# A change to a kernel

A Trainium2 kernel in Tile for eight cores. Each change is traced through the code before it is run; then its result is given, and at the end why.

## The inputs

From the reference program:

~~~python
kernel_name = 'mk_prb_d1_jaxref_r8_3ebd5c'
~~~

The reference program's inputs, by name, type and shape, before any split over the cores:

~~~text
L0_attn_hidden_states: bfloat16 [16, 512, 128]
L0_attn_Wq: bfloat16 [128, 128]
L0_attn_bq: bfloat16 [128]
L0_attn_Wk: bfloat16 [128, 128]
L0_attn_bk: bfloat16 [128]
L0_attn_Wv: bfloat16 [128, 128]
L0_attn_bv: bfloat16 [128]
L0_attn_Wo: bfloat16 [128, 128]
L0_attn_bo: bfloat16 [128]
L0_attn_rel_k: bfloat16 [41, 8]
L0_attn_rel_v: bfloat16 [41, 8]
L0_ffn_g1: bfloat16 [128]
L0_ffn_g2: bfloat16 [128]
L0_ffn_Wq: bfloat16 [128, 128]
L0_ffn_Wkc: bfloat16 [32, 128]
L0_ffn_Wvc: bfloat16 [32, 128]
L0_ffn_Wo: bfloat16 [128, 128]
L0_ffn_Wr: bfloat16 [8, 128]
L0_ffn_expert_bias: bfloat16 [8]
L0_ffn_sW1: bfloat16 [128, 128]
L0_ffn_sW2: bfloat16 [128, 128]
L0_ffn_sW3: bfloat16 [128, 128]
L0_ffn_eW1: bfloat16 [8, 128, 128]
L0_ffn_eW2: bfloat16 [8, 128, 128]
L0_ffn_eW3: bfloat16 [8, 128, 128]
~~~

## The kernel

This version passes the check below.

~~~python
import numpy as np
import ml_dtypes
import concourse.tile as tile
import concourse.bass as bass
from concourse import mybir
F32 = mybir.dt.float32
F32R = mybir.dt.float32r
BF = mybir.dt.bfloat16
AF = mybir.ActivationFunctionType
OP = mybir.AluOpType
AX = mybir.AxisListType
BIG = 1e30
def input_shard_spec():
    return {"L0_attn_hidden_states": (("core_a", "core_b", "hbm"), None, None)}
def _consts():
    c = {}
    c["ident"] = np.eye(128)
    sel = np.zeros((128, 16, 32)); mr0 = np.zeros((128, 16, 32))
    for o in range(128):
        sel[o, o // 8, o % 8] = 1
        mr0[o, o // 8, 8:24] = 1
    c["sel"] = sel.reshape(128, 512); c["mr0"] = mr0.reshape(128, 512)
    ind = np.zeros((4, 32, 512)); mq = np.zeros((4, 32, 512))
    kk = np.arange(512)
    mq[:, :8] = 1 / np.sqrt(8.0)
    for i in range(16):
        ind[:, 8 + i] = kk < 32 * i - 19
        mq[:, 8 + i] = (kk // 32 == i) / np.sqrt(8.0)
    ind[:, 24] = 1
    c["ind"] = ind.reshape(128, 512); c["mq"] = mq.reshape(128, 512)
    ohk = np.zeros((128, 70))
    for x in range(70):
        ohk[np.clip(x - 50, -20, 20) + 20, x] += 1
        ohk[40, x] -= 1
    c["ohk"] = ohk
    ohv = np.zeros((128, 512))
    for m in range(275):
        ohv[np.clip(m - 127, -20, 20) + 20, m] += 1
        ohv[40, m] -= 1
    for m in range(148):
        ohv[np.clip(m - 147, -20, 20) + 20, 275 + m] += 1
        ohv[0, 275 + m] -= 1
    c["ohv"] = ohv
    mbd = np.zeros((4, 4, 8, 32)); seli = np.zeros((4, 4, 8, 4, 32))
    for j in range(4):
        mbd[:, j, :, 3 - j::4] = 1
    for i in range(4):
        for d in range(8):
            seli[i, :, d, i, d] = 1
    c["mbd"] = mbd.reshape(128, 32); c["seli"] = seli.reshape(128, 128)
    return c
def kernel(tc, ins, outs):
    nc = tc.nc
    V, A, G, T = nc.vector, nc.scalar, nc.gpsimd, nc.tensor
    def full(t):
        return t[tuple(slice(None) for _ in t.shape)]
    A_ = lambda n: full(ins["L0_attn_" + n])
    F_ = lambda n: full(ins["L0_ffn_" + n])
    x = A_("hidden_states")
    cs = _consts()
    names = ["ident", "sel", "mr0", "ind", "ohk", "ohv", "mbd", "seli"]
    offs, w = {}, 0
    for n in names:
        offs[n] = (w, cs[n].shape[1]); w += cs[n].shape[1]
    cb_d = nc.inline_tensor(np.concatenate([cs[n] for n in names], 1).astype(ml_dtypes.bfloat16), name="cb")
    cf_d = nc.inline_tensor(np.concatenate([cs["ident"], cs["mq"]], 1).astype(np.float32), name="cf")
    rows_d = nc.inline_tensor(np.concatenate([np.full((1, 1024), -198.0), np.ones((1, 4096))], 1).astype(ml_dtypes.bfloat16), name="rows")
    from contextlib import ExitStack
    RT32 = float(np.sqrt(32.0))
    with ExitStack() as es:
        P1 = es.enter_context(tc.sbuf_pool(name="p1", bufs=1))
        PA = es.enter_context(tc.sbuf_pool(name="pa", bufs=2))
        DP = es.enter_context(tc.tile_pool(name="dp", bufs=1, space=bass.MemoryType.DRAM))
        cur, kept = {}, {}
        def once(pool, shape, dt, name, **k):
            if name not in kept:
                kept[name] = pool.tile(shape, dt, name=name, **k)
            return kept[name]
        def ring(shape, dt=F32, name="S"):
            return cur["ps"].tile(shape, dt, name=name, tag="S", bufs=cur["nS"])
        def misc(shape, dt=F32, name="M"):
            return cur["ps"].tile(shape, dt, name=name, tag="M", bufs=cur["nM"])
        def avb(shape, name):
            return cur["ps"].tile(shape, F32, name=name, tag="AV", bufs=1)
        def mm(out, lhsT, rhs, start, stop=True, **k):
            T.matmul(out, lhsT=lhsT, rhs=rhs, start=start, stop=stop, skip_group_check=True, **k)
        cur.update(ps=es.enter_context(tc.psum_pool(name="ps", bufs=1)), nS=2, nM=3)
        X = P1.tile([128, 8, 128], BF, name="X")
        for b in range(2):
            (nc.scalar if b else nc.sync).dma_start(out=X[:, 4 * b:4 * b + 4, :], in_=x[b].rearrange("(q p) e -> p q e", p=128))
        CF = P1.tile([128, 640], F32, name="CF")
        CB = P1.tile([128, w], BF, name="CB")
        C = {n: CB[:, offs[n][0]:offs[n][0] + offs[n][1]] for n in names}
        ID, IDF, MQ = C["ident"], CF[:, 0:128], CF[:, 128:640]
        def load(ap, shape, name, eng=nc.sync):
            t = P1.tile(shape, BF, name=name)
            eng.dma_start(out=t[:], in_=ap)
            return t
        nc.scalar.dma_start(out=CF[:], in_=cf_d[:, :])
        nc.scalar.dma_start(out=CB[:], in_=cb_d[:, :])
        fWq = load(F_("Wq"), [128, 128], "fWq")
        fWkc = load(F_("Wkc"), [32, 128], "fWkc")
        g12 = P1.tile([128, 2], BF, name="g12")
        nc.sync.dma_start(out=g12[:, 0:1], in_=F_("g1").unsqueeze(1))
        fWvc = load(F_("Wvc"), [32, 128], "fWvc")
        fWo = load(F_("Wo"), [128, 128], "fWo")
        aWq = load(A_("Wq"), [128, 128], "aWq")
        aWk = load(A_("Wk"), [128, 128], "aWk")
        aWv = load(A_("Wv"), [128, 128], "aWv")
        cols = P1.tile([128, 4], BF, name="cols")
        rk, rv = A_("rel_k"), A_("rel_v")
        rkt, rvt = rk.tensor, rv.tensor
        nc.sync.dma_start(out=cols[:, 2:3], in_=bass.AP(rkt, 0, [[0, 16], [1, 8], [1, 1]]))
        nc.sync.dma_start(out=cols[:, 3:4], in_=bass.AP(rkt, 320, [[0, 16], [1, 8], [1, 1]]))
        nc.sync.dma_start(out=cols[:, 0:1], in_=A_("bq").unsqueeze(1))
        nc.sync.dma_start(out=cols[:, 1:2], in_=A_("bk").unsqueeze(1))
        rk41 = load(rk, [41, 8], "rk41")
        rv41 = load(rv, [41, 8], "rv41")
        bvb = P1.tile([128, 128], BF, name="bvb")
        nc.sync.dma_start(out=bvb[:], in_=A_("bv").partition_broadcast(128))
        rvb = P1.tile([128, 2, 8], BF, name="rvb")
        nc.sync.dma_start(out=rvb[:], in_=bass.AP(rvt, 0, [[0, 128], [320, 2], [1, 8]]))
        aWo = load(A_("Wo"), [128, 128], "aWo")
        bob = P1.tile([128, 128], BF, name="bob")
        nc.sync.dma_start(out=bob[:], in_=A_("bo").partition_broadcast(128))
        nc.sync.dma_start(out=g12[:, 1:2], in_=F_("g2").unsqueeze(1))
        fWr = load(F_("Wr"), [8, 128], "fWr")
        ebb = P1.tile([128, 8], BF, name="ebb")
        nc.sync.dma_start(out=ebb[:], in_=F_("expert_bias").partition_broadcast(128))
        Wn = {}
        for n in ("1", "3", "2"):
            t = P1.tile([128, 9, 128], BF, name="Wn" + n)
            nc.sync.dma_start(out=t[:, 0:8, :], in_=F_("eW" + n).rearrange("e f d -> f e d"))
            nc.sync.dma_start(out=t[:, 8, :], in_=F_("sW" + n))
            Wn[n] = t
        Qs = P1.tile([97, 4, 1024], BF, name="Qs", tag="u2")
        Ks = P1.tile([97, 1024], BF, name="Ks")
        wsrc = P1.tile([128, 512], BF, name="wsrc")
        V.memset(wsrc[:], 0.0)
        nc.gpsimd.dma_start(out=Ks[96:97, :], in_=rows_d[:, 0:1024])
        nc.gpsimd.dma_start(out=Qs[96:97, :, :].rearrange("p a b -> p (a b)"), in_=rows_d[:, 1024:5120])
        def warm(n, rhs):
            pj = ring([128, 512])
            for _ in range(n):
                mm(pj[:], wsrc[:, 0:128], rhs, True)
        warm(28, wsrc[:])
        neg = P1.tile([128, 16], F32, name="neg")
        G.memset(neg[:], -0.5)
        wup = P1.tile([128, 1], F32, name="wup")
        A.activation(out=wup[:], in_=neg[:, 0:1], func=AF.Exp)
        zf = P1.tile([128, 128], F32, name="zf")
        G.memset(zf[:], 0.0)
        G.memset(zf[:, 64:96], 1.0)
        VF = P1.tile([128, 2, 8, 128], F32R, name="VF", tag="u1")
        V.tensor_copy(out=VF[:, 0], in_=zf[:].unsqueeze(1).to_broadcast([128, 8, 128]))
        for s in range(4):
            V.tensor_copy(out=VF[:, 1, :, 32 * s:32 * s + 32],
                          in_=(zf[:, 64:96] if s == 3 else zf[:, 0:32]).unsqueeze(1).to_broadcast([128, 8, 32]))
        rkrep = P1.tile([41, 4, 32], BF, name="rkrep")
        TB = P1.tile([128, 4, 70], BF, name="TB")
        rwt = [P1.tile([128, 4, 4, 101], BF, name=f"rw{i}") for i in range(2)]
        NRS = 3
        rst = [P1.tile([128, 16 * 288 + 96], BF, name=f"rs{i}") for i in range(NRS)]
        st = P1.tile([128, 8, 6], F32, name="st")
        mv = P1.tile([128, 8, 2], F32, name="mv")
        vv = P1.tile([128, 2, 2, 4], F32, name="vv")
        nmr = P1.tile([128, 8], F32, name="nmr")
        xnb = P1.tile([128, 8, 128], BF, name="xnb", tag="xnb")
        nx = P1.tile([128, 8, 128], F32, name="nx")
        g12f = P1.tile([128, 2], F32, name="g12f")
        V.tensor_copy(out=g12f[:, 0:1], in_=g12[:, 0:1])
        nh = P1.tile([128, 1024], BF, name="nh")
        nl = P1.tile([128, 1024], BF, name="nl")
        xnT = P1.tile([128, 1024], BF, name="xnT")
        for b in range(2):
            sl, cl = slice(4 * b, 4 * b + 4), slice(512 * b, 512 * b + 512)
            for t in range(4 * b, 4 * b + 4):
                V.bn_stats(out=st[:, t, :], in_=X[:, t, :])
            for t in range(4 * b, 4 * b + 4):
                V.bn_aggr(out=mv[:, t, :], in_=st[:, t, :])
            V.tensor_scalar(out=vv[:, b, 0, :], in0=mv[:, sl, 1], scalar1=1e-5, scalar2=None, op0=OP.add)
            V.tensor_scalar(out=vv[:, b, 1, :], in0=mv[:, sl, 1], scalar1=1.0 + 1e-6, scalar2=1e-11, op0=OP.mult, op1=OP.add)
            vf = vv[:, b].rearrange("p a b -> p (a b)")
            pw0 = G.tensor_tensor(out=vf, in0=vf, in1=neg[:, 0:8], op=OP.pow)
            V.scalar_tensor_tensor(out=nmr[:, sl], in0=mv[:, sl, 0], scalar=-1.0, in1=vv[:, b, 0, :], op0=OP.mult, op1=OP.mult)
            ptr = misc([128, 4, 128])
            for t in range(4):
                V.tensor_scalar(out=nx[:, 4 * b + t, :], in0=X[:, 4 * b + t, :], scalar1=mv[:, 4 * b + t, 0:1],
                                scalar2=vv[:, b, 1, t:t + 1], op0=OP.subtract, op1=OP.mult)
                T.transpose(ptr[:, t, :], nx[:, 4 * b + t, :], IDF)
            A.activation(out=nh[:, cl], in_=ptr[:].rearrange("p a b -> p (a b)"), func=AF.Identity, scale=g12f[:, 0:1])
            V.scalar_tensor_tensor(out=nl[:, cl], in0=ptr[:].rearrange("p a b -> p (a b)"), scalar=g12f[:, 0:1], in1=nh[:, cl],
                                   op0=OP.mult, op1=OP.subtract)
        ptw = misc([128, 8, 128], BF)
        T.transpose(ptw[:, 0, :], fWq[:], ID)
        T.transpose(ptw[:, 1, 0:32], fWkc[:], ID[0:32, 0:32])
        T.transpose(ptw[:, 2, 0:32], fWvc[:], ID[0:32, 0:32])
        WqTr = P1.tile([128, 4, 3, 32], BF, name="WqTr")
        WkTr = P1.tile([128, 3, 32], BF, name="WkTr")
        WvfT = P1.tile([128, 32], BF, name="WvfT")
        V.tensor_copy(out=WkTr[:], in_=ptw[:, 1, 0:32].unsqueeze(1).to_broadcast([128, 3, 32]))
        V.tensor_copy(out=WqTr[:], in_=ptw[:, 0, :].rearrange("p (h d) -> p h d", h=4).unsqueeze(2).to_broadcast([128, 4, 3, 32]))
        V.tensor_copy(out=WvfT[:], in_=ptw[:, 2, 0:32])
        def fproj(b, h):
            cl = slice(512 * b, 512 * b + 512)
            wt = WkTr[:] if h < 0 else WqTr[:, h]
            dst = Ks[:, cl] if h < 0 else Qs[:, h, cl]
            lo = 32 if h < 0 else 64
            pq = misc([96, 512])
            mm(pq[:], wt.rearrange("p a b -> p (a b)"), nh[:, cl], True, False)
            mm(pq[:], wt.rearrange("p a b -> p (a b)"), nl[:, cl], False)
            A.copy(out=dst[0:96], in_=pq[:])
            V.tensor_tensor(out=dst[lo:lo + 32], in0=pq[lo:lo + 32], in1=dst[lo:lo + 32], op=OP.subtract)
        def fvals(b):
            pv = misc([128, 4, 32])
            for t in range(4):
                cl = slice(512 * b + t * 128, 512 * b + t * 128 + 128)
                mm(pv[:, t, :], nh[:, cl], WvfT[:], t == 0, False)
                mm(pv[:, t, :], nl[:, cl], WvfT[:], False)
            V.tensor_copy(out=VF[:, 0, 4 * b:4 * b + 4, 0:32], in_=pv[:])
            V.tensor_copy(out=VF[:, 1, 4 * b:4 * b + 4, 32:64], in_=pv[:])
        for h in (-1, 0, 1):
            fproj(0, h)
        fvals(0)
        WT = {n: P1.tile([128, 9, 128], BF, name="WT" + n) for n in ("1", "3", "2")}
        WofT = P1.tile([128, 128], F32, name="WofT")
        WrT = P1.tile([128, 8], BF, name="WrT")
        WvT = P1.tile([128, 128], BF, name="WvT")
        WoT = P1.tile([128, 128], BF, name="WoT")
        SELQ = P1.tile([128, 512], BF, name="SELQ")
        D = P1.tile([128, 1], F32, name="D")
        bqk = P1.tile([128, 8], F32, name="bqk")
        WqTx = P1.tile([128, 512], BF, name="WqTx")
        WkTx = P1.tile([128, 512], BF, name="WkTx")
        Qn = P1.tile([128, 2, 4, 512], BF, name="Qn")
        Kn = P1.tile([128, 2, 4, 512], BF, name="Kn")
        MT = P1.tile([128, 128 * 8], BF, name="MT")
        MR = P1.tile([128, 160], BF, name="MR")
        ML = P1.tile([128, 160], BF, name="ML")
        Va = P1.tile([128, 16, 17, 16], BF, name="Va")
        BV = P1.tile([128, 2, 16, 8], F32, name="BV")
        xn = nx
        RS = {}
        def late_memsets():
            with tc.issue_after(pw0.ins):
                late_memsets_()
        def late_memsets_():
            G.memset(rkrep[:], 0.0)
            G.memset(TB[:], 0.0)
            for i in range(2):
                G.memset(rwt[i][:], 0.0)
            for i in range(2):
                G.memset(cpad[i][:], 0.0)
            G.memset(rst[0][:], 0.0)
            G.memset(Va[:], 0.0)
            G.memset(Va[:, :, 0:16, 8:9], 1.0)
            for i in range(1, NRS):
                G.memset(rst[i][:], 0.0)
            for t in range(8):
                G.tensor_scalar(out=xn[:, t, :], in0=X[:, t, :], scalar1=mv[:, t, 0:1], scalar2=vv[:, t // 4, 0, t % 4:t % 4 + 1],
                                op0=OP.subtract, op1=OP.mult)
        def xnt(b):
            ptb = misc([128, 4, 128], BF)
            for t in range(4 * b, 4 * b + 4):
                A.activation(out=xnb[:, t, :], in_=X[:, t, :], func=AF.Identity, scale=vv[:, b, 0, t % 4:t % 4 + 1], bias=nmr[:, t:t + 1])
                T.transpose(ptb[:, t % 4, :], xnb[:, t, :], ID)
            A.copy(out=xnT[:, 512 * b:512 * b + 512], in_=ptb[:].rearrange("p a b -> p (a b)"))
        def selw():
            cf = P1.tile([128, 2], F32, name="cf_")
            V.tensor_copy(out=cf[:], in_=cols[:, 2:4])
            V.tensor_tensor(out=D[:], in0=cf[:, 0:1], in1=cf[:, 1:2], op=OP.subtract)
            V.scalar_tensor_tensor(out=SELQ[:], in0=C["mr0"], scalar=D[:], in1=C["sel"], op0=OP.mult, op1=OP.add)
            pwk = misc([128, 512])
            mm(pwk[:], aWk[:], C["sel"], True)
            A.copy(out=WkTx[:], in_=pwk[:])
            pwq = misc([128, 512])
            mm(pwq[:], aWq[:], SELQ[:], True)
            A.copy(out=WqTx[:], in_=pwq[:])
        def selb():
            pb = misc([128, 16])
            for hg in range(4):
                mm(pb[:, hg:hg + 1], SELQ[:, hg * 128:hg * 128 + 128], cols[:, 0:1], hg == 0)
            for hg in range(4):
                mm(pb[:, 4 + hg:5 + hg], C["sel"][:, hg * 128:hg * 128 + 128], cols[:, 1:2], False, False)
                mm(pb[:, 4 + hg:5 + hg], C["sel"][:, hg * 128:hg * 128 + 128], cols[:, 3:4], False)
            V.tensor_copy(out=bqk[:], in_=pb[:, 0:8])
        def qk(b, hg, k):
            pq = misc([128, 512])
            mm(pq[:], (WkTx if k else WqTx)[:, hg * 128:hg * 128 + 128], xnT[:, b * 512:b * 512 + 512], True)
            if k:
                V.scalar_tensor_tensor(out=Kn[:, b, hg, :], in0=pq[:], scalar=bqk[:, 4 + hg:5 + hg], in1=C["ind"], op0=OP.add, op1=OP.add)
            else:
                V.scalar_tensor_tensor(out=Qn[:, b, hg, :], in0=pq[:], scalar=bqk[:, hg:hg + 1], in1=MQ, op0=OP.add, op1=OP.mult)
        def reltabs():
            V.tensor_copy(out=rkrep[:, :, 0:8], in_=rk41[:].unsqueeze(1).to_broadcast([41, 4, 8]))
            pt_ = misc([128, 70])
            mm(pt_[:], rkrep[:].rearrange("p a b -> p (a b)"), C["ohk"][0:41, :], True)
            for g in range(4):
                V.tensor_copy(out=TB[32 * g:32 * g + 32, g, :], in_=pt_[32 * g:32 * g + 32, :])
            pf_ = misc([128, 4, 8])
            for m in range(4):
                mm(pf_[:, m, :], C["ohv"][0:41, m * 128:m * 128 + 128], rv41[:], m == 0)
            ft = P1.tile([128, 4, 8], BF, name="ft")
            V.tensor_copy(out=ft[:], in_=pf_[:])
            fd = DP.tile([512, 8], BF, name="fd")
            nc.sync.dma_start(out=fd[:].rearrange("(m p) d -> p m d", p=128), in_=ft[:])
            fdt = fd[:].tensor
            nc.sync.dma_start(out=MT[:], in_=bass.AP(fdt, 0, [[8, 128], [1, 1024]]))
            nc.sync.dma_start(out=MR[:], in_=bass.AP(fdt, 128 * 8, [[8, 128], [1, 160]]))
            nc.sync.dma_start(out=ML[:], in_=bass.AP(fdt, 275 * 8, [[8, 128], [1, 160]]))
        def wts1():
            p_ = misc([128, 4, 128], BF)
            T.transpose(p_[:, 0, :], aWv[:], ID)
            T.transpose(p_[:, 1, :], fWo[:], ID)
            T.transpose(p_[:, 2, :], aWo[:], ID)
            T.transpose(p_[:, 3, 0:8], fWr[:], ID[0:8, 0:8])
            V.tensor_copy(out=WvT[:], in_=p_[:, 0, :])
            V.tensor_copy(out=WofT[:], in_=p_[:, 1, :])
            V.tensor_copy(out=WoT[:], in_=p_[:, 2, :])
            V.tensor_copy(out=WrT[:], in_=p_[:, 3, 0:8])
            for v in range(2):
                V.tensor_tensor(out=BV[:, v], in0=bvb[:].rearrange("p (h d) -> p h d", d=8),
                                in1=rvb[:, v, :].unsqueeze(1).to_broadcast([128, 16, 8]), op=OP.add)
        def vals(b):
            pvv = misc([128, 4, 128])
            for t in range(4):
                mm(pvv[:, t, :], xnT[:, (4 * b + t) * 128:(4 * b + t) * 128 + 128], WvT[:], t == 0)
            for v in range(2):
                V.tensor_tensor(out=Va[:, 8 * b + v:8 * b + 8:2, 0:16, 0:8], in0=pvv[:].rearrange("p t (h d) -> p t h d", d=8),
                                in1=BV[:, v].unsqueeze(1).to_broadcast([128, 4, 16, 8]), op=OP.add)
        def near(b, hg, qt):
            u = 4 * b + hg
            rw = rwt[u % 2]
            pr_ = misc([128, 280])
            mm(pr_[:], Qn[:, b, hg, qt * 128:qt * 128 + 128], TB[:].rearrange("p a b -> p (a b)"), True)
            (A.copy if u < 2 else V.tensor_copy)(out=rw[:, qt, :, 0:70], in_=pr_[:].rearrange("p (a b) -> p a b", a=4))
            if qt == 3:
                rd = once(DP, [128, 1616], BF, f"rd{u}")
                nc.sync.dma_start(out=rd[:], in_=rw[:].rearrange("p a b c -> p (a b c)"))
                rs = RS[u] = rst[u % NRS]
                rsv = rs[:, 0:16 * 288].rearrange("p (a c) -> p a c", c=288)
                for i in range(4):
                    src = bass.AP(rd[:].tensor, 32 * i * 1616 + 31, [[1615, 32], [101, 16], [1, 70]])
                    nc.sync.dma_start(out=rsv[32 * i:32 * i + 32, :, 96 + 32 * i + 13:96 + 32 * i + 83], in_=src)
        def moew(n, lo, hi):
            pa = misc([128, 8, 128], BF)
            for e in range(lo, hi):
                T.transpose(pa[:, e - lo, :], Wn[n][:, e, :], ID)
            A.copy(out=WT[n][:, lo:hi, :], in_=pa[:, 0:hi - lo, :])
        from functools import partial as F
        qcs, cms = {}, {}
        cpad = [P1.tile([128, 4, 4, 32], BF, name=f"cpad{i}") for i in range(2)]
        subs = {}
        def sub_a(u, g):
            b, hg = u // 4, u % 4
            if g == 0:
                cms[u] = PA.tile([128, 4, 4], F32, name="cm")
            s = subs[u, g] = misc([128, 4, 96])
            for qt in range(4):
                q0 = qt * 128
                lo = min(max(q0 - 32, 0), 320)
                mm(s[:, qt, :], Qn[32 * g:32 * g + 32, b, hg, q0:q0 + 128], Kn[32 * g:32 * g + 32, b, hg, lo:lo + 192:2], qt == 0, False)
        def sub_b(u, g):
            rs, s = RS[u], subs[u, g]
            for qt in range(4):
                q0 = qt * 128
                lo = min(max(q0 - 32, 0), 320)
                k0, k1 = max(q0 - 32, 0), min(q0 + 160, 512)
                base = (qt * 4 + g) * 288 + 96 + k0 - q0 + 32
                mm(s[:, qt, (k0 - lo) // 2:(k1 - lo) // 2], ID, rs[:, base:base + k1 - k0:2], False)
            V.tensor_reduce(out=cms[u][:, :, g], in_=s[:], axis=AX.X, op=OP.max)
        def set_c(u, off):
            b, hg = u // 4, u % 4
            cp = cpad[u % 2]
            V.tensor_scalar(out=cp[:, :, :, 24], in0=cms[u][:], scalar1=-1.0, scalar2=-off, op0=OP.mult, op1=OP.add)
            pc_ = misc([128, 4, 128])
            for qt in range(4):
                mm(pc_[:, qt, :], cp[:, qt].rearrange("p a b -> p (a b)"), ID, qt == 0)
            qc = qcs[u] = PA.tile([128, 512], BF, name="qc")
            V.tensor_tensor(out=qc[:], in0=pc_[:].rearrange("p a b -> p (a b)"), in1=Qn[:, b, hg, :], op=OP.add)
        pre = [F(fproj, 0, 2), F(fproj, 0, 3), F(xnt, 0), selw, selb, F(qk, 0, 0, 0), late_memsets, reltabs]
        pre += [F(near, 0, 0, qt) for qt in range(4)] + [F(fproj, 1, h) for h in (-1, 0, 1)] + [F(fvals, 1)] + [F(fproj, 1, h) for h in (2, 3)]
        pre += [F(qk, 0, 0, 1), F(qk, 0, 1, 0)] + [F(near, 0, 1, qt) for qt in range(4)] + [F(qk, 0, 1, 1), wts1, F(vals, 0)]
        pre += [F(f, 0, g) for g in range(4) for f in (sub_a, sub_b)] + [F(set_c, 0, 55.0), F(qk, 0, 2, 0), F(qk, 0, 2, 1)]
        class Filler:
            def __init__(self, items, slots):
                self.items, self.n, self.k, self.done = items, slots, 0, 0
            def __call__(self):
                self.k += 1
                upto = min(len(self.items), -(-len(self.items) * self.k // (self.n - 2)))
                while self.done < upto:
                    self.items[self.done]()
                    self.done += 1
        OA = P1.tile([128, 8, 4, 32], F32, name="OA")
        RR = P1.tile([128, 160], F32, name="RR")
        def ffn_out(b, pr, po):
            pe_ = PA.tile([128, 512], F32, name="pe_")
            V.tensor_copy(out=pe_[:], in_=po[:])
            pt3 = misc([128, 4, 128])
            for t in range(4):
                T.transpose(pt3[:, t, :], pe_[:, 128 * t:128 * t + 128], IDF)
            rl = RR[:, 128 + 16 * b + 8 * pr:136 + 16 * b + 8 * pr].rearrange("p (t h) -> p t h", t=4)
            V.reciprocal(out=rl, in_=pt3[:, :, 64:128:32])
            V.tensor_tensor(out=OA[:, 4 * b:4 * b + 4, 2 * pr:2 * pr + 2, :],
                            in0=pt3[:, :, 0:64].rearrange("p t (h d) -> p t h d", h=2),
                            in1=rl.unsqueeze(3).to_broadcast([128, 4, 2, 32]), op=OP.mult)
        fill = Filler(pre, 16)
        for b in range(2):
            for pr in range(2):
                po = avb([128, 512], "po")
                for kt in range(4):
                    s = ring([128, 2, 512])
                    for j in range(2):
                        h = 2 * pr + j
                        mm(s[:, j, :], Ks[:, b * 512 + kt * 128:b * 512 + kt * 128 + 128], Qs[:, h, b * 512:b * 512 + 512], True)
                    p = PA.tile([128, 2, 512], F32R, name="pfx", tag="pt", bufs=6)
                    A.activation(out=p[:], in_=s[:], func=AF.Exp, scale=1.0 / RT32)
                    for j in range(2):
                        mm(po[:], VF[:, j, b * 4 + kt, :], p[:, j, :], kt == 0 and j == 0, kt == 3 and j == 1)
                    fill()
                ffn_out(b, pr, po)
        X2 = OA[:].rearrange("p t h d -> p t (h d)")
        ss = P1.tile([128, 2, 8], F32, name="ss")
        junk = P1.tile([128, 128], F32, name="junk")
        lg = P1.tile([128, 8, 8], F32, name="lg")
        tk = P1.tile([128, 8, 8], F32, name="tk")
        CBR = {}
        OTs = {}
        def res_a(b):
            po2 = misc([128, 4, 128])
            for t in range(4):
                T.transpose(po2[:, t, :], OA[:, 4 * b + t].rearrange("p h d -> p (h d)"), IDF)
            OT = PA.tile([128, 4, 128], F32, name="OT", tag="pe_")
            A.copy(out=OT[:], in_=po2[:])
            OTs[b] = OT
        def res_b(b):
            OT = OTs[b]
            pw = misc([128, 4, 128])
            for t in range(4):
                mm(pw[:, t, :], OT[:, t, :], WofT[:], t == 0)
            V.tensor_tensor(out=X2[:, 4 * b:4 * b + 4, :], in0=pw[:], in1=xn[:, 4 * b:4 * b + 4, :], op=OP.add)
            for t in range(4 * b, 4 * b + 4):
                V.scalar_tensor_tensor(out=junk[:], in0=X2[:, t, :], scalar=1.0, in1=X2[:, t, :], op0=OP.mult, op1=OP.mult,
                                       accum_out=ss[:, 0, t:t + 1])
            sl = slice(4 * b, 4 * b + 4)
            V.tensor_scalar(out=ss[:, 1, sl], in0=ss[:, 0, sl], scalar1=1 / 128.0, scalar2=1e-6, op0=OP.mult, op1=OP.add)
            G.tensor_tensor(out=ss[:, 1, sl], in0=ss[:, 1, sl], in1=neg[:, 0:4], op=OP.pow)
            if b == 0:
                V.tensor_copy(out=g12f[:, 1:2], in_=g12[:, 1:2])
            for t in range(4 * b, 4 * b + 4):
                G.tensor_scalar(out=nx[:, t, :], in0=X2[:, t, :], scalar1=ss[:, 1, t:t + 1], scalar2=None, op0=OP.mult)
        def res2_a(b):
            cl = slice(512 * b, 512 * b + 512)
            pt2 = misc([128, 4, 128])
            for t in range(4):
                T.transpose(pt2[:, t, :], nx[:, 4 * b + t, :], IDF)
            p2 = pt2[:].rearrange("p a b -> p (a b)")
            A.activation(out=nh[:, cl], in_=p2, func=AF.Identity, scale=g12f[:, 1:2])
            V.scalar_tensor_tensor(out=nl[:, cl], in0=p2, scalar=g12f[:, 1:2], in1=nh[:, cl], op0=OP.mult, op1=OP.subtract)
        def res2_b(b):
            pl = misc([128, 4, 8])
            for t in range(4):
                tok = slice(512 * b + 128 * t, 512 * b + 128 * t + 128)
                mm(pl[:, t, :], nh[:, tok], WrT[:], t == 0, False)
                mm(pl[:, t, :], nl[:, tok], WrT[:], False)
            V.tensor_tensor(out=lg[:, 4 * b:4 * b + 4, :], in0=pl[:], in1=ebb[:].unsqueeze(1).to_broadcast([128, 4, 8]), op=OP.add)
            for t in range(4 * b, 4 * b + 4):
                V.max(out=tk[:, t, :], in_=lg[:, t, :])
        rts = {}
        def route_a():
            t1b = tk[:, :, 0:1].to_broadcast([128, 8, 8])
            t2b = tk[:, :, 1:2].to_broadcast([128, 8, 8])
            rt = once(P1, [128, 4, 8, 8], F32, "rt")
            V.tensor_tensor(out=rt[:, 0], in0=lg[:], in1=t1b, op=OP.subtract)
            A.activation(out=rt[:, 1], in_=rt[:, 0], func=AF.Exp)
            rz = once(P1, [128, 6, 8], F32, "rz")
            V.tensor_tensor(out=rz[:, 1, :].unsqueeze(2), in0=tk[:, :, 1:2], in1=tk[:, :, 0:1], op=OP.subtract)
            A.activation(out=rz[:, 1, :], in_=rz[:, 1, :], func=AF.Exp)
            V.tensor_reduce(out=rz[:, 0, :], in_=rt[:, 1], axis=AX.X, op=OP.add)
            V.reciprocal(out=rz[:, 0, :], in_=rz[:, 0, :])
            V.scalar_tensor_tensor(out=rz[:, 1, :], in0=rz[:, 1, :], scalar=-1.0, in1=rz[:, 0, :], op0=OP.add, op1=OP.mult)
            A.activation(out=rz[:, 1, :], in_=rz[:, 1, :], func=AF.Exp)
            V.tensor_scalar(out=rz[:, 2, :], in0=rz[:, 1, :], scalar1=1.0, scalar2=None, op0=OP.add)
            V.reciprocal(out=rz[:, 2, :], in_=rz[:, 2, :])
            V.tensor_tensor(out=rz[:, 3, :], in0=rz[:, 1, :], in1=rz[:, 2, :], op=OP.mult)
            V.tensor_tensor(out=rz[:, 4, :], in0=rz[:, 2, :], in1=rz[:, 3, :], op=OP.subtract)
            V.tensor_tensor(out=rt[:, 2], in0=lg[:], in1=t2b, op=OP.is_ge)
            V.tensor_tensor(out=rt[:, 2], in0=rt[:, 2], in1=rz[:, 3, :].unsqueeze(2).to_broadcast([128, 8, 8]), op=OP.mult)
            V.tensor_tensor(out=rt[:, 3], in0=lg[:], in1=t1b, op=OP.is_ge)
            V.tensor_tensor(out=rt[:, 3], in0=rt[:, 3], in1=rz[:, 4, :].unsqueeze(2).to_broadcast([128, 8, 8]), op=OP.mult)
            cmb = once(P1, [128, 64], BF, "cmb")
            V.tensor_tensor(out=cmb[:].rearrange("p (e t) -> p t e", e=8), in0=rt[:, 2], in1=rt[:, 3], op=OP.add)
            rts["cmb"] = cmb
        def route_b():
            cmb = rts["cmb"]
            pc = misc([64, 128], BF)
            T.transpose(pc[:], cmb[:], ID)
            cmT = once(P1, [64, 128], BF, "cmT")
            V.tensor_copy(out=cmT[:], in_=pc[:])
            cd = once(DP, [64, 128], BF, "cd")
            nc.sync.dma_start(out=cd[:], in_=cmT[:])
            for b in range(2):
                cbr = once(P1, [128, 8, 512], BF, f"CBR{b}", tag=f"u{b + 1}")
                nc.sync.dma_start(out=cbr[:], in_=cd[:].rearrange("(e t) q -> e (t q)", e=8)[:, b * 512:b * 512 + 512].partition_broadcast(128))
                CBR[b] = cbr
        def xbias():
            G.tensor_tensor(out=X2[:], in0=X2[:], in1=X[:], op=OP.add)
            G.tensor_tensor(out=X2[:], in0=X2[:], in1=bob[:].unsqueeze(1).to_broadcast([128, 8, 128]), op=OP.add)
        ob = P1.tile([128, 8, 128], BF, name="ob", tag="xnb")
        PD = P1.tile([128, 4, 16, 168], BF, name="PD")
        xes = {}
        def unit(u, plan, delay=False):
            b, hg = u // 4, u % 4
            qc, rs = qcs[u], RS[u]
            xt = avb([128, 512], "xt")
            def av(kt, pt):
                n1 = 128 * (kt + 1)
                for v, q0, q1 in ((1, 0, n1), (0, n1, 512)):
                    for g in range(4):
                        h = 4 * hg + g
                        if q1 > q0:
                            mm(xt[32 * g:32 * g + 32, q0:q1], Va[:, 2 * (4 * b + kt) + v, h:h + 2, :].rearrange("p a b -> p (a b)"),
                               pt[:, g, q0:q1], kt == 0 and v == 1, False, tile_position=(0, 32 * g))
            def keep(kt, pt):
                q0 = max(0, kt * 128 - 20)
                q1 = min(512, kt * 128 + 148)
                G.tensor_copy(out=PD[:, kt, 4 * hg:4 * hg + 4, q0 - kt * 128 + 20:q1 - kt * 128 + 20], in_=pt[:, :, q0:q1])
            prev, pts = None, []
            for kt in range(4):
                pl = plan[kt]
                pt = PA.tile([128, 4, 512], BF, name="pt", tag="pt", bufs=6)
                ss_ = [ring([128, 2, 512]) for _ in range(2)]
                for g in range(4):
                    mm(ss_[g // 2][:, g % 2, :], Kn[32 * g:32 * g + 32, b, hg, kt * 128:kt * 128 + 128], qc[32 * g:32 * g + 32, :], True, False)
                for f in pl.get("R", []):
                    f()
                for gp in range(2):
                    s = ss_[gp]
                    for j in range(2):
                        g = 2 * gp + j
                        def rel(qt, c, q0, q1):
                            base = (qt * 4 + g) * 288 + 96 + c
                            mm(s[:, j, qt * 128 + q0:qt * 128 + q1], rs[:, base:base + 128], ID[:, q0:q1], False)
                        rel(kt, 32, 0, 128)
                        if kt < 3:
                            rel(kt + 1, -96, 0, 32)
                        if kt > 0:
                            rel(kt - 1, 160, 108, 128)
                    A.activation(out=pt[:, 2 * gp:2 * gp + 2, :], in_=s[:], func=AF.Exp)
                if not delay:
                    keep(kt, pt)
                for f in pl.get("F", []):
                    f()
                if prev is not None:
                    av(*prev)
                for f in pl.get("C", []):
                    f()
                prev = (kt, pt)
                pts.append(prev)
            if delay:
                for p in pts:
                    keep(*p)
            last = prev
            def finish():
                av(*last)
                if hg == 0:
                    xes[b] = PA.tile([128, 4, 512], BF, name="xe")
                V.tensor_copy(out=xes[b][:, hg, :], in_=xt[:])
            return finish
        def tail(b, qt):
            st_ = {}
            t_ = 4 * b + qt
            def band():
                bd = misc([128, 16, 32])
                first = [True] * 4
                sets = [(qt, 20 + 4 * (8 * i + jj), i, jj, MT, 124 - 4 * (8 * i + jj)) for jj in range(8) for i in range(4)]
                l = [(qt - 1, 148 + 4 * jj, 0, jj, ML, 124 - 4 * jj - 108) for jj in range(0, 5)] if qt > 0 else []
                r = [(qt + 1, 4 * (jj - 3), 3, jj, MR, 124 - 4 * (24 + jj)) for jj in range(3, 8)] if qt < 3 else []
                for k in range(5):
                    sets += l[k:k + 1] + r[k:k + 1]
                for kt, col, i, jj, mt, s0 in sets:
                    mm(bd[32 * i:32 * i + 32, :, 4 * jj:4 * jj + 4], mt[:, 8 * s0:8 * s0 + 32], PD[:, kt, :, col:col + 4],
                       first[i], False, tile_position=(0, 32 * i))
                    first[i] = False
                u4 = st_["u4"] = PA.tile([128, 16, 32], BF, name="u4", tag="u4", bufs=4)
                V.tensor_tensor(out=u4[:], in0=bd[:], in1=C["mbd"].unsqueeze(1).to_broadcast([128, 16, 32]), op=OP.mult)
            def comp():
                u4 = st_["u4"]
                xc = misc([128, 4, 128])
                for i in range(4):
                    for g in range(4):
                        mm(xc[32 * g:32 * g + 32, :, 32 * i:32 * i + 32], C["seli"][:, 32 * i:32 * i + 32],
                           u4[:, g:16:4, :], i == 0, False, tile_position=(0, 32 * g))
                xf = st_["xf"] = PA.tile([128, 4, 128], BF, name="xf")
                V.tensor_tensor(out=xf[:], in0=xc[:], in1=xes[b][:, :, qt * 128:qt * 128 + 128], op=OP.add)
            def norm():
                xf = st_["xf"]
                pn = misc([128, 16, 32], BF)
                for hg in range(4):
                    T.transpose(pn[:, 4 * hg:4 * hg + 4, :].rearrange("p a b -> p (a b)"), xf[:, hg, :], ID)
                ra = RR[:, 16 * t_:16 * t_ + 16]
                V.reciprocal(out=ra, in_=pn[:, :, 8])
                an = st_["an"] = PA.tile([128, 16, 8], BF, name="an")
                V.tensor_tensor(out=an[:], in0=pn[:, :, 0:8], in1=ra.unsqueeze(2).to_broadcast([128, 16, 8]), op=OP.mult)
            def back():
                pa_ = misc([128, 128], BF)
                T.transpose(pa_[:], st_["an"][:].rearrange("p a b -> p (a b)"), ID)
                aT = st_["aT"] = PA.tile([128, 128], BF, name="aT")
                V.tensor_copy(out=aT[:], in_=pa_[:])
            def wo():
                pw_ = misc([128, 128])
                mm(pw_[:], st_["aT"][:], WoT[:], True)
                V.tensor_tensor(out=X2[:, t_, :], in0=pw_[:], in1=X2[:, t_, :], op=OP.add)
            return [band, comp, norm, back, wo]
        def mix(*lists):
            keyed = [((i + 0.5) / len(l), k, f) for k, l in enumerate(lists) for i, f in enumerate(l)]
            return [f for _, _, f in sorted(keyed, key=lambda t: (t[0], t[1]))]
        def gather(lo, hi, tag):
            n = (hi - lo) * 128
            every = P1.tile([128, 8, n], BF, name="every", tag=tag)
            with tc.collective(replica_groups=[list(range(8))], shared_outs=[every[:]], sems=1) as cc:
                (recv,) = cc.sems
                cc.remote_dma_broadcast_einops(every[:], ob[:, lo:hi, :].rearrange("p t e -> p (t e)"), remote_sem=recv,
                                               repeat="R p f -> S p R f")
                cc.wait_inc(recv, 16, acquire=[every[:]])
            b, q = lo // 4, lo % 4
            for r in range(8):
                nc.sync.dma_start(
                    out=outs[0][2 * r + b].rearrange("(q p) e -> p q e", p=128)[:, q:q + hi - lo, :],
                    in_=every[:, r, :].rearrange("p (t e) -> p t e", t=hi - lo))
        t0 = [tail(0, qt) for qt in range(4)]
        extra = {0: {1: [F(res_a, 0)], 2: [F(res_b, 0)], 3: [F(xnt, 1)]},
                 1: {0: [F(res_a, 1)], 1: [F(res_b, 1), xbias], 2: [F(vals, 1)], 3: [F(res2_a, 0)]},
                 2: {1: [F(res2_b, 0)], 2: [F(res2_a, 1)], 3: [F(res2_b, 1), route_a]},
                 3: {1: [F(moew, "1", 0, 8)], 2: [F(moew, "3", 0, 8)], 3: [F(moew, "2", 0, 8)]},
                 4: {0: [route_b]},
                 5: {0: [t0[0][1]], 1: [t0[1][1], t0[0][2]], 2: [t0[1][2], t0[0][3]], 3: [t0[1][3], t0[0][4]]},
                 6: {0: [t0[2][1], t0[1][4]], 1: [t0[3][1], t0[2][2]], 2: [t0[3][2], t0[2][3]], 3: [t0[3][3], t0[2][4]]},
                 7: {0: [t0[3][4]]}}
        fin = None
        with tc.manual_schedule(engines={mybir.EngineType.PE}):
            for u in range(8):
                plan = [{"R": [], "F": [], "C": []} for _ in range(4)]
                if fin is not None:
                    plan[0]["C"].append(fin)
                if u == 4:
                    for k in range(4):
                        plan[k]["C"].append(t0[k][0])
                if u < 6:
                    plan[0]["F"] += [F(near, (u + 2) // 4, (u + 2) % 4, qt) for qt in range(4)]
                if u < 7:
                    for k, gs in ((1, (0, 1)), (2, (2, 3))):
                        plan[k]["R"] += [F(sub_a, u + 1, g) for g in gs]
                        plan[k]["F"] += [F(sub_b, u + 1, g) for g in gs]
                    plan[3]["F"] += [F(set_c, u + 1, 55.0)]
                for k, fs in extra.get(u, {}).items():
                    plan[k]["F"] += fs
                if u < 5:
                    plan[3]["F"] += [F(qk, (u + 3) // 4, (u + 3) % 4, 0), F(qk, (u + 3) // 4, (u + 3) % 4, 1)]
                fin = unit(u, plan, u == 4)
            fin()
        for n in ("1", "3", "2"):
            moew(n, 8, 9)
        def moe(b, items):
            fill = Filler(items, 9)
            tok = slice(b * 512, b * 512 + 512)
            pm = avb([128, 4, 128], "pm")
            for i, e in enumerate((8, 0, 1, 2, 3, 4, 5, 6, 7)):
                ab = ring([128, 2, 512])
                mm(ab[:, 0, :], WT["1"][:, e, :], nh[:, tok], True)
                mm(ab[:, 1, :], WT["3"][:, e, :], nh[:, tok], True)
                hm = PA.tile([128, 3, 512], BF, name="hm", tag="pt", bufs=6)
                sa = hm[:, 0, :]
                A.activation(out=sa, in_=ab[:, 0, :], func=AF.Silu)
                h = hm[:, 1, :]
                V.tensor_tensor(out=h, in0=ab[:, 1, :], in1=sa, op=OP.mult)
                if e < 8:
                    h2 = hm[:, 2, :]
                    (G if e % 2 else V).tensor_tensor(out=h2, in0=h, in1=CBR[b][:, e, :], op=OP.mult)
                    h = h2
                for t in range(4):
                    mm(pm[:, t, :], h[:, t * 128:t * 128 + 128], WT["2"][:, e, :], i == 0 and t == 0, i == 8)
                fill()
            V.tensor_tensor(out=ob[:, 4 * b:4 * b + 4, :], in0=pm[:], in1=X2[:, 4 * b:4 * b + 4, :], op=OP.add)
        def exact_ffn(b, pr):
            cl = slice(512 * b, 512 * b + 512)
            V.memset(Ks[96:97, cl], 1.0)
            VX = PA.tile([128, 2, 4, 128], F32R, name="VX", tag="pt", bufs=6)
            QX = PA.tile([97, 4, 512], BF, name="QX", tag="pt", bufs=6)
            V.tensor_copy(out=VX[:, 0], in_=zf[:].unsqueeze(1).to_broadcast([128, 4, 128]))
            for s in range(4):
                V.tensor_copy(out=VX[:, 1, :, 32 * s:32 * s + 32],
                              in_=(zf[:, 64:96] if s == 3 else zf[:, 0:32]).unsqueeze(1).to_broadcast([128, 4, 32]))
            pv = misc([128, 4, 32])
            for t in range(4):
                c2 = slice(512 * b + t * 128, 512 * b + t * 128 + 128)
                mm(pv[:, t, :], nh[:, c2], WvfT[:], t == 0, False)
                mm(pv[:, t, :], nl[:, c2], WvfT[:], False)
            V.tensor_copy(out=VX[:, 0, :, 0:32], in_=pv[:])
            V.tensor_copy(out=VX[:, 1, :, 32:64], in_=pv[:])
            cp = cpad[0]
            for j in range(2):
                pq = misc([96, 512])
                wt = WqTr[:, 2 * pr + j].rearrange("p a b -> p (a b)")
                mm(pq[:], wt, nh[:, cl], True, False)
                mm(pq[:], wt, nl[:, cl], False)
                A.copy(out=QX[0:96, j, :], in_=pq[:])
                V.tensor_tensor(out=QX[64:96, j, :], in0=pq[64:96], in1=QX[64:96, j, :], op=OP.subtract)
                pc_ = misc([97, 4, 128])
                for t in range(4):
                    s = misc([128, 512])
                    mm(s[:], QX[0:96, j, 128 * t:128 * t + 128], Ks[0:96, cl], True)
                    mx = PA.tile([128, 1], F32, name="mx")
                    V.tensor_reduce(out=mx[:], in_=s[:], axis=AX.X, op=OP.max)
                    V.tensor_scalar(out=cp[:, t, 3, 24:25], in0=mx[:], scalar1=-1.0, scalar2=None, op0=OP.mult)
                    mm(pc_[:, t, :], cp[:, t].rearrange("p a b -> p (a b)")[:, 24:121], ID, t == 0)
                V.tensor_copy(out=QX[96:97, j, :], in_=pc_[96:97].rearrange("p a b -> p (a b)"))
            po = avb([128, 512], "po")
            for kt in range(4):
                s = ring([128, 2, 512])
                for j in range(2):
                    mm(s[:, j, :], Ks[:, b * 512 + kt * 128:b * 512 + kt * 128 + 128], QX[:, j, :], True)
                p = PA.tile([128, 2, 512], F32R, name="pfx", tag="pt", bufs=6)
                A.activation(out=p[:], in_=s[:], func=AF.Exp, scale=1.0 / RT32)
                for j in range(2):
                    mm(po[:], VX[:, j, kt, :], p[:, j, :], kt == 0 and j == 0, kt == 3 and j == 1)
            ffn_out(b, pr, po)
        def exact_c(u):
            b, hg = u // 4, u % 4
            for qt in range(4):
                near(b, hg, qt)
            rs = RS[u]
            cms[u] = PA.tile([128, 4, 4], F32, name="cm")
            for qt in range(4):
                for g in range(4):
                    s = misc([128, 512])
                    q0 = qt * 128
                    k0, k1 = max(q0 - 32, 0), min(q0 + 160, 512)
                    base = (qt * 4 + g) * 288 + 96 + k0 - q0 + 32
                    mm(s[:], Qn[32 * g:32 * g + 32, b, hg, q0:q0 + 128], Kn[32 * g:32 * g + 32, b, hg, :], True, False)
                    mm(s[:, k0:k1], ID, rs[:, base:base + k1 - k0], False)
                    V.tensor_reduce(out=cms[u][:, qt, g:g + 1], in_=s[:], axis=AX.X, op=OP.max)
            set_c(u, 0.0)
        def exact():
            for b in range(2):
                cl = slice(512 * b, 512 * b + 512)
                ptr = misc([128, 4, 128])
                for t in range(4):
                    V.tensor_scalar(out=nx[:, 4 * b + t, :], in0=X[:, 4 * b + t, :], scalar1=mv[:, 4 * b + t, 0:1],
                                    scalar2=vv[:, b, 1, t:t + 1], op0=OP.subtract, op1=OP.mult)
                    T.transpose(ptr[:, t, :], nx[:, 4 * b + t, :], IDF)
                pf = ptr[:].rearrange("p a b -> p (a b)")
                A.activation(out=nh[:, cl], in_=pf, func=AF.Identity, scale=g12f[:, 0:1])
                V.scalar_tensor_tensor(out=nl[:, cl], in0=pf, scalar=g12f[:, 0:1], in1=nh[:, cl], op0=OP.mult, op1=OP.subtract)
            for i in range(2):
                V.memset(cpad[i][:], 0.0)
            for b in range(2):
                for pr in range(2):
                    exact_ffn(b, pr)
            V.memset(cpad[0][:], 0.0)
            for t in range(8):
                V.tensor_scalar(out=xn[:, t, :], in0=X[:, t, :], scalar1=mv[:, t, 0:1], scalar2=vv[:, t // 4, 0, t % 4:t % 4 + 1],
                                op0=OP.subtract, op1=OP.mult)
            for b in range(2):
                res_a(b)
                res_b(b)
            xbias()
            for b in range(2):
                res2_a(b)
                res2_b(b)
            route_a()
            route_b()
            for u in range(8):
                exact_c(u)
                unit(u, [{}] * 4)()
                if u % 4 == 3:
                    for qt in range(4):
                        for f in tail(u // 4, qt):
                            f()
            moe(0, [])
        def unsafe():
            ok = P1.tile([128, 160], F32, name="ok")
            cnt = P1.tile([128, 1], F32, name="cnt")
            V.tensor_scalar(out=ok[:], in0=RR[:], scalar1=1e-35, scalar2=None, op0=OP.is_gt)
            V.scalar_tensor_tensor(out=ok[:], in0=RR[:], scalar=1e28, in1=ok[:], op0=OP.is_lt, op1=OP.mult, accum_out=cnt[:])
            pk = misc([1, 1])
            mm(pk[:], cnt[:], zf[:, 64:65], True)
            flag = P1.tile([1, 1], mybir.dt.int32, name="flag")
            V.tensor_scalar(out=flag[:], in0=pk[:], scalar1=-1.0, scalar2=160.0 * 128, op0=OP.mult, op1=OP.add)
            return nc.values_load(flag[0:1, 0:1], min_val=0, max_val=160 * 128)
        tails = [tail(1, qt) for qt in range(4)]
        moe(0, mix(tails[0], tails[1], tails[2], tails[3]))
        with tc.If(unsafe() > 0):
            exact()
        gather(0, 4, "u1")
        moe(1, [])
        gather(4, 8, "u2")
~~~

## The check

Each version is built for the chip and then run in the instruction-level simulator with its race detector on. The run must end, and the outputs must be finite and agree with the reference within bounds. A version can fail by a data race, a semaphore race, a deadlock, NaN or inf, wrong values, a read of memory that it has not written, or a refusal by the build. The simulator fills memory that was never written with NaN and refuses most reads of bytes that still belong to an earlier tile. Tile gives a tile its slot at its first write; tiles of one tag take their slots in the order in which the code first writes them, while other ready work may be reordered; a deadlock over slots is found when the kernel is built.

## Change 1, to the kernel above

~~~diff
--- before.py
+++ after.py
@@ -381,7 +381,7 @@
         pre = [F(fproj, 0, 2), F(fproj, 0, 3), F(xnt, 0), selw, selb, F(qk, 0, 0, 0), late_memsets, reltabs]
         pre += [F(near, 0, 0, qt) for qt in range(4)] + [F(fproj, 1, h) for h in (-1, 0, 1)] + [F(fvals, 1)] + [F(fproj, 1, h) for h in (2, 3)]
         pre += [F(qk, 0, 0, 1), F(qk, 0, 1, 0)] + [F(near, 0, 1, qt) for qt in range(4)] + [F(qk, 0, 1, 1), wts1, F(vals, 0)]
-        pre += [F(f, 0, g) for g in range(4) for f in (sub_a, sub_b)] + [F(set_c, 0, 55.0), F(qk, 0, 2, 0), F(qk, 0, 2, 1)]
+        pre += [F(f, 0, g) for g in range(4) for f in (sub_a, sub_b)] + [F(set_c, 0, 60.0), F(qk, 0, 2, 0), F(qk, 0, 2, 1)]
         class Filler:
             def __init__(self, items, slots):
                 self.items, self.n, self.k, self.done = items, slots, 0, 0
@@ -652,7 +652,7 @@
                     for k, gs in ((1, (0, 1)), (2, (2, 3))):
                         plan[k]["R"] += [F(sub_a, u + 1, g) for g in gs]
                         plan[k]["F"] += [F(sub_b, u + 1, g) for g in gs]
-                    plan[3]["F"] += [F(set_c, u + 1, 55.0)]
+                    plan[3]["F"] += [F(set_c, u + 1, 60.0)]
                 for k, fs in extra.get(u, {}).items():
                     plan[k]["F"] += fs
                 if u < 5:
~~~

### Trace

1. Hunk 1, the `pre` list: `F(set_c, 0, 55.0)` becomes `F(set_c, 0, 60.0)`. It touches the value written to `cpad[0][:, :, :, 24]` for unit 0. Hunk 2, the unit loop: `F(set_c, u + 1, 55.0)` becomes `60.0`, which covers units 1 to 7 (`u < 7`), alternating `cpad[1]`, `cpad[0]`. No tag, bank, semaphore, shape or index changes. The `set_c(u, 0.0)` inside `exact_c` stays as it is.

2. Instruction legality and order. `V.tensor_scalar(out=cp[:, :, :, 24], in0=cms[u][:], scalar1=-1.0, scalar2=-off, op0=OP.mult, op1=OP.add)` now carries -60.0 as an immediate. The Trainium skill's VectorE page says an immediate is fp32, and 60 is exact. The access patterns and dependencies are identical, so no race, slot cycle, out-of-bounds access or build refusal has a new place to start.

3. Where the number goes. `cp` is bf16, and `set_c` transposes it with `ID` into `pc_`. Then `V.tensor_tensor(out=qc[:], in0=pc_..., in1=Qn[...])` adds it to row 24 of each 32-row group. `MQ` row 24 is zero (`mq` fills rows 0..7 and 8..23), so row 24 of `qc` is just the rounded -cm-60. `Kn` row 24 has `ind[:, 24] = 1`, provided the projection contributes zero there: `sel` fills only columns 0..7, so `WkTx` and `bqk` give zero. Every key of a query row therefore receives the same shift, both in the far part and in the copy kept in `PD`.

4. Does the shift cancel? `unit` writes `pt = exp(s)`, and `Va` column 8 holds 1.0, so numerator and denominator share the factor. `tail` adds the `PD` band terms through `comp`, then `norm` takes `V.reciprocal(out=ra, in_=pn[:, :, 8])` and multiplies. The band terms use the same `pt`, so they carry the factor too. The quotient is independent of the offset, apart from range effects.

5. Small end of the range. `sub_a` and `sub_b` take the max over 96 sampled keys per query, from the same `Qn`, `Kn` and `rs` as `unit`. At least one key thus reaches score cm, and the denominator is at least about e^-60 = 8.8e-27. Do smaller terms underflow? The bf16 normal floor is about 1.2e-38, i.e. e^-87, so only keys some 27 below the sampled max vanish, worth 2e-12 each. Against 512 keys that is negligible. `xf`, `an`, `u4` and `pn` at 1e-26 are normal bf16 values, and 1/l near 1.1e26 is finite in fp32.

6. Large end. Overflow needs a key exceeding the sampled max by about 88 + 60 = 148, previously 143. The change moves away from inf.

7. The guard. `unsafe` counts `RR` entries that are `> 1e-35` and `< 1e28`, and takes `160.0 * 128` minus the count. Could 60 trip it? ln(1e28) = 64.47, while 1/l is at most e^60 = 1.14e26; margin 4.47 in the exponent, down from 9.47. The rounding of -cm-60 to bf16 eats into it: for a magnitude in 64..128 the half-step is 0.25, in 512..1024 it is 2, in 1024..2048 it is 4. Consuming the margin would take scores of about 2000. Layer-normalised inputs scaled by 1/sqrt(8) give no sign of that, though the input scale is not printed. The FFN columns 128..159 of `RR` never see `set_c`.

8. If the guard did fire, `tc.If(unsafe() > 0)` runs `exact()`, which recomputes with `set_c(u, 0.0)` over all keys. Its code is untouched, and a trip would lead there rather than straight to wrong output.

9. bf16 rounding of the offset itself: cm+60 for cm near 5 is 65, step 0.5, whereas cm+55 = 60 has step 0.25. The larger rounding is common to the row and cancels as in step 4; it cannot skew weights between keys.

10. Weighing: the riskiest change is the reduced headroom under the 1e28 bound, closed by e^60 = 1.14e26 against `scalar=1e28, ... op0=OP.is_lt`, with the exact branch behind it. Nothing structural moved, and the softmax quotient cancels the constant. The forecast is a pass.

Verdict before the run: it passes the check (chance of passing: 95 in 100).

### Result

The version passed the check.

## Why change 1 passed

A near version produced NaN or inf:

~~~text
concourse.bass_interp.WorkerFailure: Worker process crashed during simulation: 1 (exit code 1), 2 (exit code 1), 3 (exit code 1), 4 (exit code 1), 5 (exit code 1), 6 (exit code 1), 7 (exit code 1), 8 (exit code 1)
Worker 1 raised bass_rust.NonfiniteError: dt.float32@S_943_set:[[1024, 128], [1, 1024]]_acted has 130426 nonfinite elements, 99.50714111328125%
(The other workers' errors are in this exception's `raised`, and on stderr.)
~~~

From that version to this one:

~~~diff
--- before.py
+++ after.py
@@ -382,5 +382,5 @@
         pre += [F(near, 0, 0, qt) for qt in range(4)] + [F(fproj, 1, h) for h in (-1, 0, 1)] + [F(fvals, 1)] + [F(fproj, 1, h) for h in (2, 3)]
         pre += [F(qk, 0, 0, 1), F(qk, 0, 1, 0)] + [F(near, 0, 1, qt) for qt in range(4)] + [F(qk, 0, 1, 1), wts1, F(vals, 0)]
-        pre += [F(f, 0, g) for g in range(4) for f in (sub_a, sub_b)] + [F(set_c, 0, 55.0), F(qk, 0, 2, 0), F(qk, 0, 2, 1)]
+        pre += [F(f, 0, g) for g in range(4) for f in (sub_a, sub_b)] + [F(set_c, 0, 60.0), F(qk, 0, 2, 0), F(qk, 0, 2, 1)]
         class Filler:
             def __init__(self, items, slots):
@@ -653,5 +653,5 @@
                         plan[k]["R"] += [F(sub_a, u + 1, g) for g in gs]
                         plan[k]["F"] += [F(sub_b, u + 1, g) for g in gs]
-                    plan[3]["F"] += [F(set_c, u + 1, -300.0)]
+                    plan[3]["F"] += [F(set_c, u + 1, 60.0)]
                 for k, fs in extra.get(u, {}).items():
                     plan[k]["F"] += fs
~~~

It holds because a shift common to one query row cancels. `set_c` writes -cm-off into `cpad`, and it lands in `qc` row 24, where `mq` leaves zeros and `ind[:, 24] = 1` gives every key the same factor. Numerator, `PD` band and the ones column of `Va` all carry it, and `ra` divides it out. The rule, from the code: off must keep exp finite above and, to stay out of the `exact()` branch, the row sum inside the guard below.

Above, `A.activation(out=pt[...], in_=s[:], func=AF.Exp)` gets the score minus cm minus 60, so a key must exceed the sampled maximum by about 148 to overflow fp32. Below, the sampled maximum itself is a key of the row, so the sum is at least about e^-60 = 8.8e-27 and 1/l at most about 1.1e26, under the `1e28` of `unsafe`.

The near version passed `-300.0` to `set_c(u + 1, ...)`. There -off is +300, so a key at the maximum gets an exponent of +300, far past the fp32 limit near 88. The message reports 130426 nonfinite of 131072 elements in a [128, 1024] fp32 tensor named `S_..._acted`: likely that exp over a `ring` tile of 2 x 512 columns. The error stopped the run there, so the later `tc.If(unsafe() > 0)` could not rescue it.

On a chip. No chip run of this version is shown, and a pass in the simulator leaves that open.

The trace in hindsight. The forecast was right. Steps 4, 6 and 7 decided it: the shift cancels, the overflow side recedes from about 143 to 148, and the guard keeps 64.47 - 60 = 4.47 in the exponent. Step 5 has one false item: "`xf`, `an`, `u4` and `pn` at 1e-26". `an` is `pn` times `ra`, the normalised quotient, so it does not carry the e^-60 factor; the conclusion stands for the others. The pass settles that outputs stay within bounds on the test's inputs, the input scale that step 7 left open. It does not show whether the guard branch was taken; that is not printed.

To carry over. When a softmax shift constant changes, follow its sign into the exp and check both ends: overflow above the row maximum, and the smallest row sum against any guard on its reciprocal.
